# A change to a kernel

A Trainium2 kernel in raw Bass. Each change is traced through the code before it is run; then its result is given, and at the end why.

## The kernel

This version passes the check below. Parts that the changes do not touch are left out, as marked.

~~~python
from contextlib import ExitStack
import concourse.bass as bass
from concourse import mybir
P = 128
ALU = mybir.AluOpType
ACT = mybir.ActivationFunctionType
F32 = mybir.dt.float32
BF16 = mybir.dt.bfloat16
F16 = mybir.dt.float16
U16 = mybir.dt.uint16
F32R = mybir.dt.float32r
I8 = mybir.dt.int8
AX_X = mybir.AxisListType.X
B, TOK, D = 16, 256, 512
TT = TOK // P
KC = D // P
H0, DH0 = 16, 32
# ... lines 18 to 20 left out
GROUPS = H0 // 2
# ... lines 22 to 34 left out
def build(nc, t, out):
    ctx = ExitStack()
    def sb(stack, name, shape, dt=F32):
        return stack.enter_context(nc.sbuf_tensor(name, shape, dt))
    def ps(stack, name, shape, dt=F32):
        return stack.enter_context(nc.psum_tensor(name, shape, dt))
    def sem(name):
        return ctx.enter_context(nc.semaphore(name))
    with ctx:
# ... lines 44 to 142 left out
        def affine_dve(dst, bank, j, g, b, done):
            for c in range(2):
                k = 2 * j + c
                last = nc.vector.tensor_scalar(dst[:, k, :], bank[:, c * TOK:(c + 1) * TOK], g[:, k:k + 1],
                                               b[:, k:k + 1], ALU.mult, ALU.add)
# ... lines 148 to 157 stand in the diff
            return [f for fills in phases for g in range(GROUPS) for f in fills.get(g, [])]
        def both(*names):
            return [(n, j) for n in names for j in range(2)]
        P_A_FILLS = {0: both("hT@1"), 1: [("q1@1", 0)], 2: [("q1@1", 1)], 3: [("k1@1", 0)],
                     4: [("k1@1", 1)], 5: [("v1@1", 0)], 6: [("v1@1", 1)]}
        P_B_FILLS = {0: [("k2", 0)], 1: [("k2", 1)], 2: [("v2", 0)], 3: both("o1"),
                     5: both("h2T") + [("q2", 0)], 6: [("q2", 1)], 7: both("hT") + [("v2", 1)]}
        P_Y_FILLS = {1: [("k2", 0)], 2: [("k2", 1)], 3: both("o1"), 4: [("v2", 0)],
                     5: both("h2T") + [("q2", 0)], 6: [("q2", 1)], 7: [("v2", 1)]}
        P_Z_FILLS = {3: both("o2")}
        ORDER = {
            "first": both("hT@0", "q1@0", "k1@0", "v1@0") + listed(P_A_FILLS, P_B_FILLS),
            "loop": listed(PHASE2_FILLS, PHASE1_FILLS),
            "peeled": listed(PHASE2_FILLS, without(PHASE1_FILLS, "hT")),
# ... lines 172 to 179 stand in the diff
            bank = bank_of(stage, name, j)
            n = fills_of(stage, bank).index((name, j))
            if stage != "first":
                n += len(fills_of("first", bank))
                n += len(fills_of("loop", bank)) * (b if stage == "loop" else ROUNDS)
# ... lines 185 to 187 left out
        QUANTISED = ("q1", "k1", "v1", "q2", "k2", "v2")
        def kind_of(name):
            return name.split("@")[0]
        def quantised_before(stage, b, name, j):
            def those(s):
                return [f for f in ORDER[s] if kind_of(f[0]) in QUANTISED]
            n = those(stage).index((name, j))
            if stage != "first":
                n += len(those("first")) + len(those("loop")) * (b if stage == "loop" else ROUNDS)
# ... lines 197 to 199 left out
        class Phase:
            def __init__(self, a, n, stage, b, fills, q_at, v_at, o_fill=None, tiles=None):
                self.a, self.n, self.stage, self.b, self.fills = a, n, stage, b, fills
                self.q_at, self.v_at, self.o_fill = q_at, v_at, o_fill
                self.tiles = a if tiles is None else tiles
                self.ctx_at = {id(PHASE2_FILLS): 4, id(P_A_FILLS): 4, id(P_Y_FILLS): 0}.get(id(fills))
                self.ctx_seq = 0 if stage == "first" else b + 1
                self.early = ("o1", 1) in fills.get(3, [])
            def group(self, g):
                return GROUPS * self.n + g
            def steps(self, g):
                return self.fills.get(g, [])
        def at(stage, b, name, j):
# ... lines 213 to 219 stand in the diff
        TURNED = ("hT", "h2T")
        def turned_before(stage, b, name, j):
            def those(s, fills=None):
                return [f[0] for f in (ORDER[s] if fills is None else fills)
                        if f[1] == 0 and kind_of(f[0]) in TURNED]
            n = 0
            if stage != "first":
                n += len(those("first")) + len(those("loop")) * (b if stage == "loop" else ROUNDS)
# ... lines 228 to 231 left out
        W_CHUNKS = len(WEIGHTS) * KC
        STAGES = 2 * TT
        FIRST_CHUNKS = 3 * KC
        Q_FIRST, Q_LAST = 18, 18 + 12 * (ROUNDS + 1) + 6
        P_A = Phase(0, 0, "first", 0, P_A_FILLS, (3, 4), 6, None, 1)
        P_B = Phase(0, 1, "first", -1, P_B_FILLS, (9, 10), 12, ("first", 0, "o1", 1))
        TWO0 = Phase(1, 2, "loop", 0, {}, (Q_FIRST - 2, Q_FIRST - 1), Q_FIRST)
        P_Y = phase2("last", B - 2, 30, P_Y_FILLS)
        P_Z = Phase(1, 31, "last", B - 1, P_Z_FILLS, (Q_LAST - 2, Q_LAST - 1), Q_LAST, ("last", B - 1, "o2", 1), 0)
        def round_phases(stage, b):
            two_ = phase2(stage, b, 2 * b + 2, PHASE2_FILLS)
# ... lines 243 to 249 stand in the diff
        with ExitStack() as one:
            rows1 = sb(one, "rows1", [P, 2, D])
            rows.update({n: rows1[:, i] for i, n in enumerate(ROWS1)})
            w1 = {n: sb(one, "w_" + n, [P, 2, KC, D], F32R) for n in WEIGHTS}
            wo = [sb(one, f"w_a{i + 1}_wo", [P, KC, D]) for i in range(2)]
            x_in = sb(one, "x_in", [P, TT, D])
            ctx_in = sb(one, "ctx_in", [P, KC, TOK])
            x_bo = sb(one, "x_bo", [P, TT, D])
            x1 = sb(one, "x1", [P, TT, D])
            x2 = sb(one, "x2", [P, TT, D])
            xhat = sb(one, "xhat", [P, TT, D])
            turned = sb(one, "turned", [P, KC, TOK])
            hT = sb(one, "hT", [P, 2, KC, TOK], F32R)
            ctxT = sb(one, "ctxT", [P, 2, KC, TOK], F32R)
            oT = sb(one, "oT", [P, KC, TOK])
            qT = [sb(one, f"qT{i}", [P, KC, TOK], BF16) for i in range(2)]
            kT = [sb(one, f"kT{i}", [P, KC, TOK], BF16) for i in range(2)]
            vQ = [sb(one, f"vQ{i}", [P, TT, D], F16) for i in range(2)]
# ... lines 268 to 274 stand in the diff
            dsum = sb(one, "dsum", [P, 2, 4])
            rsum = sb(one, "rsum", [P, 2, 4])
            qk_scale4 = sb(one, "qk_scale4", [P, 2, 4])
            delta_w4 = sb(one, "delta_w4", [P, 2, 4])
            S = [ps(one, f"S{i}", [P, 2, 2, TOK]) for i in range(2)]
            O = [ps(one, f"O{i}", [P, 2, TOK]) for i in range(2)]
            PJ = [ps(one, f"PJ{i}", [P, 512]) for i in range(2)]
# ... lines 282 to 299 left out
            quantised = sem("quantised")
            scores_done = sem("scores_done")
            max_done = sem("max_done")
            bias_done = sem("bias_done")
            exp_done = sem("exp_done")
            dsum_done = sem("dsum_done")
# ... lines 306 to 312 stand in the diff
                i = c % STAGES
                if STAGES <= c < 2 * STAGES:
# ... lines 315 to 328 left out
            def chunks_beside(g):
                n = -(-(W_CHUNKS - FIRST_CHUNKS) // GROUPS)
# ... lines 331 to 341 left out
            def pe_fill(pe, where):
                stage, b, name, j = where
                kind = kind_of(name)
                bank = bank_of(stage, name, j)
                n = before(*where)
                if not (isinstance(n, int) and n == 0):
                    pe.wait_ge(pj_emptied[bank], n)
                if kind == "hT" or kind == "h2T":
                    seq = {"hT@0": 0, "hT@1": 1, "hT": b + 3, "h2T": b + 1}[name]
                    m = 0 if name == "hT@0" else (1 if name == "hT@1" else (ln_x(seq) if kind == "hT" else ln_x1(seq)))
                    pe.wait_ge(ln["xhat_done"], TT * (m + 1))
                    ins = transpose_chunks(PJ[bank], xhat, j)
                elif kind in ("o1", "o2"):
                    if stage == "first":
                        done = 1
                    elif name == "o2@15":
                        done = 32
                    elif stage == "last":
                        done = 30 if kind == "o1" else 31
                    else:
                        done = 2 * b + (2 if kind == "o1" else 3)
                    pe.wait_ge(oT_done, 2 * done)
                    if stage == "first":
                        pe.wait_ge(wo_loaded[0], 16)
                    ins = by_token(PJ[bank], wo[0 if kind == "o1" else 1], oT, j)
                else:
                    from_ctx = kind in ("k2", "v2")
                    if from_ctx:
                        pe.wait_ge(ctx_low_done, 2 * (1 if stage == "first" else b + 2))
                    else:
                        pe.wait_ge(turned_low_done, 2 * turned_before(*where))
                    w = "a" + kind[1] + "_w" + kind[0]
                    if stage == "first":
                        wait_weight(pe, w)
                    ins = (by_token_split if kind[0] == "v" else by_channel_split)(
                        PJ[bank], w1[w], ctxT if from_ctx else hT, j)
# ... lines 378 to 432 stand in the diff
                wait_filled(act, where)
                n = quantised_before(*where)
                if not (isinstance(n, int) and n < 2):
                    act.wait_ge(quantised, n - 1)
                d = DELTA[kind_of(name)]
                nc.scalar.activation(q8[:, bank, :], PJ[bank][:], ACT.Copy,
                                     scale=inv[:, d:d + 1]).then_inc(pj_emptied[bank], 1)
            def act_transposed(act, where):
# ... lines 441 to 443 left out
                if not (isinstance(n, int) and n == 0):
                    act.wait_ge(turned_low_done, 2 * n)
                i = "2" if kind_of(name) == "h2T" else "1"
                affine_act(turned, PJ[0], 0, cols[f"ln{i}_g"], cols[f"ln{i}_b"], pj_emptied[0])
                wait_emptied(act, where)
                nc.scalar.copy(hT[:, 0, 0:2, :], turned[:, 0:2, :]).then_inc(turned_high_done, 1)
            def wait_ctx(eng, ph, prev):
                eng.wait_ge(ctx_loaded, 16 * (ph.ctx_seq + 1))
                if prev is not None:
                    wait_filled(eng, at(prev.stage, prev.b, "v2", 1))
# ... lines 454 to 456 left out
            def act_exp(act, ph, g):
                n = ph.group(g)
                s = g % 2
                act.wait_ge(bias_done, n + 1)
                if not (isinstance(n, int) and n < 2):
                    act.wait_ge(prob_scaled, 4 * (n - 1))
                for i in range(4):
                    nc.scalar.activation(e[:, s, i, :], S[s][:, i // 2, i % 2, :], ACT.Exp, bias=bias[:, s, i:i + 1],
                                         scale=qk_scale[:, ph.a:ph.a + 1],
                                         accum_out=sums[:, s, i:i + 1]).then_inc(exp_done, 1)
            def act_oT(act, ph, half):
                act.wait_ge(pv_done, ph.group((half + 1) * GROUPS // 2))
                if half == 0 and ph.o_fill:
# ... lines 470 to 477 stand in the diff
            def transposed(ph, g, j):
                return [at(ph.stage, ph.b, n, i) for n, i in ph.steps(g)
                        if kind_of(n) in ("hT", "h2T") and i == j]
            def act_phase(act, ph, prev):
                for g in range(GROUPS):
# ... lines 483 to 504 stand in the diff
                return 0 if stage == "last" else int(name[1]) - 1
            def dve_widen(dve, where):
                stage, b, name, j = where
                bank = bank_of(stage, name, j)
                dst = DEST[kind_of(name)][tiles_of(stage, name)]
                dst = dst[:, j, :] if name[0] == "v" else dst[:, 2 * j:2 * j + 2, :].rearrange("p c n -> p (c n)")
                wait_emptied(dve, where)
                nc.vector.tensor_copy(dst, q8[:, bank, :]).then_inc(quantised, 1)
            def dve_transposed(dve, where):
                stage, b, name, j = where
                n = turned_before(stage, b, name, 0)
                wait_filled(dve, where)
                i = "2" if kind_of(name) == "h2T" else "1"
                affine_dve(turned, PJ[1], 1, cols[f"ln{i}_g"], cols[f"ln{i}_b"], pj_emptied[1])
                wait_emptied(dve, where)
                nc.vector.tensor_copy(hT[:, 0, 2:4, :], turned[:, 2:4, :]).then_inc(turned_high_done, 1)
                dve.wait_ge(turned_high_done, 2 * (n + 1))
                nc.vector.tensor_tensor(hT[:, 1], turned[:], hT[:, 0], ALU.subtract).then_inc(turned_low_done, 2)
            def dve_ctx(dve, ph, prev):
                wait_ctx(dve, ph, prev)
                nc.vector.tensor_copy(ctxT[:, 0, 2:4, :], ctx_in[:, 2:4, :]).then_inc(ctx_high_done, 1)
                dve.wait_ge(ctx_high_done, 2 * (ph.ctx_seq + 1))
                nc.vector.tensor_tensor(ctxT[:, 1, 2:4, :], ctx_in[:, 2:4, :], ctxT[:, 0, 2:4, :],
                                        ALU.subtract).then_inc(ctx_low_done, 1)
            def dve_max(dve, ph, g):
                dve.wait_ge(scores_done, ph.group(g) + 1)
                nc.vector.tensor_reduce(negmax[:, g % 2, :], S[g % 2][:].rearrange("p i q n -> p (i q) n"), AX_X,
                                        ALU.max, negate=True).then_inc(max_done, 1)
            def dve_probs(dve, ph, g, fills=()):
                n = ph.group(g)
                s = g % 2
                dve.wait_ge(dsum_done, n + 1)
                nc.vector.reciprocal(rsum[:, s, :], dsum[:, s, :]).then_inc(rsum_done, 1)
                for where in fills:
# ... lines 539 to 545 stand in the diff
            def dve_residual(dve, where):
                stage, b, name, j = where
                seq = {"first": 0, "last": B - 1 if name in ("o1", "o2@15") else B - 2}.get(
                    stage, b + 1 if name == "o1" else b)
                wait_filled(dve, where)
                if name == "o1":
# ... lines 552 to 561 left out
            def dve_ln_x1(dve, stage, b, m):
                for j in range(TT):
                    wait_emptied(dve, (stage, b, "o1", j))
                ln_stats(dve, ln, x1, m)
            def dve_phase(dve, ph, prev, nxt):
                for g in range(GROUPS):
# ... lines 568 to 586 stand in the diff
                    if ("o1", 1) in ph.steps(5):
                        if g == 6:
                            dve_ln_x1(dve, ph.stage, ph.b, ln_x1(ph.b + 1))
                        if g == 7:
                            ln_xhat(dve, ln, x1, xhat, ln_x1(ph.b + 1))
                    if ph.early and g == 4:
# ... lines 593 to 600 left out
                    elif ("hT", 1) in ph.steps(HT_AT):
                        if g == STATS_X_AT:
                            dve.wait_ge(x_loaded, 16 * (ph.b + 4))
                            ln_stats(dve, ln, x_in, ln_x(ph.b + 3))
                        if g == XHAT_X_AT:
# ... lines 606 to 613 stand in the diff
                                        ALU.mult).then_inc(bias_done, 1)
            def pool_dsum(pool, ph, g):
                pool.wait_ge(exp_done, 4 * (ph.group(g) + 1))
                nc.gpsimd.tensor_tensor(dsum[:, g % 2, :], sums[:, g % 2, :], delta_w4[:, ph.a, :],
                                        ALU.mult).then_inc(dsum_done, 1)
            def pool_x_bo(pool, b, j):
                if j == 0:
                    pool.wait_ge(x_loaded, 16 * (b + 1))
                ins = nc.gpsimd.tensor_tensor(x_bo[:, j, :], x_in[:, j, :], rows["a1_bo"], ALU.add)
                if j == TT - 1:
                    ins.then_inc(x_bo_done, 1)
            def pool_x1_bo(pool, b, j):
                if j == 0:
                    pool.wait_ge(x2_stored, 16 * b + 1)
                ins = nc.gpsimd.tensor_tensor(x2[:, j, :], x1[:, j, :], rows["a2_bo"], ALU.add)
# ... lines 629 to 635 stand in the diff
                                        ALU.subtract).then_inc(ctx_low_done, 1)
            def pool_phase(pool, ph, nxt):
                for g in range(GROUPS):
# ... lines 639 to 647 stand in the diff
                        wait_emptied(pool, ("first", 0, "o1", g - 5))
                        pool_x_bo(pool, 1, g - 5)
                    if g in (0, 1) and ph.a == 0 and ph.stage in ("loop", "peeled"):
                        if g == 0:
                            pool.wait_ge(ln["xhat_done"], TT * (ln_x1(ph.b + 1) + 1))
# ... lines 653 to 663 stand in the diff
                        ln_rstd(pool, ln, ln_x1(ph.b + 1))
                    if g == (5 if ph is P_B else STATS_X_AT) and ("hT", 1) in ph.steps(HT_AT):
                        ln_rstd(pool, ln, ln_x(ph.b + 3))
            DELTA = {"q1": 0, "k1": 1, "v1": 2, "q2": 4, "k2": 5, "v2": 6}
            DEST = {"q1": qT, "k1": kT, "v1": vQ, "q2": qT, "k2": kT, "v2": vQ}
            HEAVY0 = [("first", 0, n, j) for n in ("q1@0", "k1@0", "v1@0") for j in range(2)]
            with nc.Block() as block:
                @block.sync
                def _(sp):
# ... lines 673 to 697 left out
                        sp.wait_ge(w_low_done, W_CHUNKS)
                        sp.dma_start(x2[:], x_v[2]).then_inc(x_ahead_loaded, 16)
                        sp.dma_start(wo[1][:], w_view(t["a2_wo"])).then_inc(wo_loaded[1], 16)
# ... lines 701 to 716 stand in the diff
                            for what in (after or {}).get(g, []):
                                what()
                    def store(stage, b, name="o2"):
                        for j in range(TT):
                            wait_emptied(sp, (stage, b, name, j))
                        sp.dma_start(mid[B - 1 if name == "o2@15" else b], x2[:]).then_inc(x2_stored, 16)
# ... lines 723 to 729 left out
                    turn_phase(P_A, {
# ... lines 731 to 734 left out
                    with sp.Fori(0, ROUNDS) as b:
                        prev, two_, one_ = round_phases("loop", b)
                        b2, b3, ctx_done = sp.snap(b + 2), sp.snap(b + 3), sp.snap(2 * (b + 2))
                        turn_phase(two_, {5: [lambda: load_ctx(b2, ctx_done)]})
                        turn_phase(one_, {0: [lambda: load_x(b3, b3)], 6: [lambda: store("loop", b)]})
                    prev, two_, one_ = round_phases("peeled", ROUNDS)
# ... lines 741 to 747 left out
                def _(pool):
# ... lines 749 to 765 left out
                    with pool.Fori(0, ROUNDS) as b:
                        prev, two_, one_ = round_phases("loop", b)
                        pool_phase(pool, two_, one_)
                        pool_phase(pool, one_, phase2("loop", b + 1, 2 * b + 4, {}))
                    prev, two_, one_ = round_phases("peeled", ROUNDS)
# ... lines 771 to 775 left out
                def _(dve):
# ... lines 777 to 800 left out
                    dve_transposed(dve, ("first", 0, "hT@0", 1))
                    dve.wait_ge(x_loaded, 32)
                    ln_stats(dve, ln, x_in, 1)
# ... lines 804 to 810 stand in the diff
                        prev, two_, one_ = round_phases("loop", b)
                        dve_phase(dve, two_, prev, one_)
                        dve_phase(dve, one_, two_, phase2("loop", b + 1, 2 * b + 4, {}))
                    prev, two_, one_ = round_phases("peeled", ROUNDS)
                    dve_phase(dve, two_, prev, one_)
                    dve_phase(dve, one_, two_, P_Y)
                    dve_phase(dve, P_Y, one_, P_Z)
                    dve_phase(dve, P_Z, P_Y, None)
                    dve_drain(dve, P_Z)
                    for j in range(TT):
                        dve_residual(dve, ("last", B - 2, "o2@15", j))
                @block.scalar
                def _(act):
# ... lines 824 to 827 left out
                    act_transposed(act, ("first", 0, "hT@0", 0))
                    for where in HEAVY0:
                        act_quantise(act, where)
                    act_phase(act, P_A, None)
                    act_phase(act, P_B, P_A)
                    with act.Fori(0, ROUNDS) as b:
                        prev, two_, one_ = round_phases("loop", b)
                        act_phase(act, two_, prev)
                        act_phase(act, one_, two_)
                    prev, two_, one_ = round_phases("peeled", ROUNDS)
                    act_phase(act, two_, prev)
                    act_phase(act, one_, two_)
                    act_phase(act, P_Y, one_)
# ... lines 841 to 843 left out
                def _(pe):
                    pe.wait_ge(ident_ready, 1)
                    for j in range(2):
                        pe_fill(pe, ("first", 0, "hT@0", j))
                    for where in HEAVY0:
                        pe_fill(pe, where)
                    pe_scores(pe, P_A, 0)
                    pe_phase(pe, P_A, None, P_B)
                    pe_phase(pe, P_B, P_A, TWO0)
                    pe.wait_ge(quantised, Q_FIRST - 1)
                    pe.wait_ge(wo_loaded[1], 16)
                    with pe.Fori(0, ROUNDS) as b:
                        prev, two_, one_ = round_phases("loop", b)
                        pe_phase(pe, two_, prev, one_)
                        pe_phase(pe, one_, two_, phase2("loop", b + 1, 2 * b + 4, {}))
                    prev, two_, one_ = round_phases("peeled", ROUNDS)
                    pe_phase(pe, two_, prev, one_)
                    pe_phase(pe, one_, two_, P_Y)
                    pe_phase(pe, P_Y, one_, P_Z)
                    pe_phase(pe, P_Z, P_Y, None)
                    pe_drain(pe, P_Z)
                    for j in range(2):
                        pe_fill(pe, ("last", B - 2, "o2@15", j))
        HC = FC // 2
        PAIRS = H1 // 2
        with ExitStack() as both_halves:
# ... lines 870 to 876 left out
            stage = sb(both_halves, "stage", [P, 3, 1024])
            stage_up = stage[:, 0:2, :].rearrange("p s (g k n) -> p s g k n", g=2, k=KC)
            stage_down = stage[:, 2, :].rearrange("p (s d) -> p s d", s=2)
            base = sb(both_halves, "base", [P, TT, D])
# ... lines 881 to 894 left out
            AG = [ps(both_halves, f"AG{i}", [P, 512]) for i in range(2)]
            Y = [ps(both_halves, f"Y{i}", [P, 512]) for i in range(2)]
# ... lines 897 to 901 left out
            def feed_forward_half(half, attends, tag, first_half):
# ... lines 903 to 989 left out
                def pe_project(pe, b, name, j):
# ... lines 991 to 994 left out
                    if name == "v":
                        ins = by_token_split(AG[j], w2["Wv"], parts4, j)
                    else:
                        ins = by_channel_split(AG[j], w2["W" + name], parts4, j)
                    ins.then_inc(ag_filled[j], 1)
                def pe_up(pe, b, f):
                    j = f % 2
                    if attends and first(b) and f < 2:
                        pe.wait_ge(first_half.ag_emptied[j], first_half.fills)
# ... lines 1004 to 1007 left out
                    for g in range(2):
                        for k in range(KC):
                            ins = split_matmul(AG[j][:, g * TOK:(g + 1) * TOK], lambda l: up[:, f, l, k, g, :],
                                               lambda r: h3_parts[:, r, k, :], k == 0, k == KC - 1)
                    ins.then_inc(ag_filled[j], 1)
                def pe_down(pe, b, f):
# ... lines 1014 to 1022 left out
                    for tt in range(TT):
                        ins = split_matmul(Y[tt][:], lambda l: mid_parts[:, f % 2, l, tt * P:(tt + 1) * P],
                                           lambda r: down[:, f, r, :], f == 0, f == HC - 1)
                    ins.then_inc(down_done, 1)
                def pe_scores4(pe, s, p):
# ... lines 1028 to 1033 left out
                    for qt in range(TT):
                        for i in range(2):
                            r = DH1 * i
                            ins = nc.tensor.matmul(X4[i][:, qt, :], q4T[r:r + DH1, p, qt * P:(qt + 1) * P],
                                                   k4T[r:r + DH1, p, :], start=True, stop=True)
                            if qt == TT - 1:
                                ins.then_inc(scores4_done, 1)
                def pe_transpose4(pe, s, p):
                    for h in (2 * p, 2 * p + 1):
                        pe.wait_ge(exp4_done, TT * (H1 * s + h + 1))
                        for qt in range(TT):
                            for kc in range(TT):
                                ins = nc.tensor.transpose(X4[h % 2][:, kc, qt * P:(qt + 1) * P],
                                                          e4[:, h % 2, qt, kc * P:(kc + 1) * P], ident[:])
                        ins.then_inc(probs4_transposed, 1)
                def pe_pv4(pe, s, p):
# ... lines 1050 to 1054 left out
                    for kc in range(TT):
                        for i in range(2):
                            h = 2 * p + i
                            ins = nc.tensor.matmul(O4[p // 2][i * DH1:(i + 1) * DH1, (p % 2) * TOK:(p % 2 + 1) * TOK],
                                                   v4[:, kc, h * DH1:(h + 1) * DH1], p4T[:, i, kc, :],
                                                   start=(kc == 0), stop=(kc == TT - 1))
                    ins.then_inc(pv4_done, 1)
                def pe_back4(pe, s):
                    pe.wait_ge(oT4_done, 2 * (s + 1))
                    for qt in range(TT):
                        for p in range(PAIRS):
                            ins = nc.tensor.transpose(O4[qt][:, p * P:(p + 1) * P],
                                                      oT4[:, p, qt * P:(qt + 1) * P], ident[:])
                        ins.then_inc(back4_done, 1)
# ... lines 1069 to 1164 left out
                def act_w2_high(act, i):
                    w, k, raw = w2_piece(i)
                    act.wait_ge(w2_staged[i % 2], 16 * (i // 2 + 1))
                    if attends:
                        for j in range(2):
                            act.wait_ge(first_half.ag_filled[j], first_half.fills - 1)
# ... lines 1171 to 1198 left out
                def act_h3_high(act, b):
# ... lines 1200 to 1205 left out
                    elif attends:
                        act.wait_ge(first_half.ag_filled[1], first_half.fills - 2)
# ... lines 1208 to 1217 left out
                def act_k(act, b):
# ... lines 1219 to 1221 left out
                    for c in range(2):
                        ins = nc.scalar.activation(k_outT[:, c, :], AG[0][:, c * TOK:(c + 1) * TOK],
                                                   ACT.Identity, bias=cols["bk"][:, c:c + 1])
                    ins.then_inc(ag_emptied[0], 1)
# ... lines 1226 to 1230 left out
                def act_q(act, b):
                    act.wait_ge(ag_filled[0], fill2(b, "q") + 1)
                    for c in range(2):
                        ins = nc.scalar.activation(q4T[:, c, :], AG[0][:, c * TOK:(c + 1) * TOK],
                                                   ACT.Identity, bias=bq_scaled[:, c:c + 1], scale=SCALE1)
                    ins.then_inc(ag_emptied[0], 1)
                def act_exp4(act, s, p):
                    for h in (2 * p, 2 * p + 1):
# ... lines 1239 to 1241 left out
                        for qt in range(TT):
                            nc.scalar.activation(e4[:, h % 2, qt, :], X4[h % 2][:, qt, :], ACT.Exp,
                                                 bias=negmax4[:, h % 2, qt:qt + 1],
                                                 accum_out=sums4[:, qt, h:h + 1]).then_inc(exp4_done, 1)
# ... lines 1246 to 1251 left out
                def act_oT4(act, s):
                    act.wait_ge(pv4_done, PAIRS * s + 2)
                    act.wait_ge(h4_filled[1], s + 2 if not (isinstance(s, int) and s == B - 1) else B)
# ... lines 1255 to 1354 left out
                def dve_h3_parts(dve, b):
# ... lines 1356 to 1361 left out
                    elif attends:
                        dve.wait_ge(first_half.ag_filled[1], first_half.fills - 2)
# ... lines 1364 to 1384 left out
                def dve_k(dve, b):
# ... lines 1386 to 1388 left out
                    for c in range(2, 4):
                        ins = nc.vector.tensor_scalar(k_outT[:, c, :], AG[1][:, (c - 2) * TOK:(c - 1) * TOK],
                                                      cols["bk"][:, c:c + 1], None, ALU.add)
                    ins.then_inc(ag_emptied[1], 1)
# ... lines 1393 to 1397 left out
                def dve_q(dve, b):
                    dve.wait_ge(ag_filled[1], fill2(b, "q") + 1)
                    for c in range(2, 4):
                        ins = nc.vector.tensor_scalar(q4T[:, c, :], AG[1][:, (c - 2) * TOK:(c - 1) * TOK],
                                                      cols["bq"][:, c:c + 1], SCALE1, ALU.add, ALU.mult)
                    ins.then_inc(ag_emptied[1], 1)
# ... lines 1404 to 1411 left out
                def dve_oT4(dve, s):
                    dve.wait_ge(pv4_done, PAIRS * (s + 1))
                    dve.wait_ge(h4_filled[1], s + 2 if not (isinstance(s, int) and s == B - 1) else B)
                    nc.vector.tensor_copy(oT4[:, 2:4, :], O4[1][:].rearrange("p (h n) -> p h n", h=2)).then_inc(
                        oT4_done, 1)
                def dve_result(dve, s):
# ... lines 1418 to 1420 left out
                    for qt in range(TT):
                        dve.wait_ge(back4_done, TT * s + qt + 1)
# ... lines 1423 to 1426 left out
                    for qt in range(TT):
                        dve.wait_ge(normed, TT * s + qt + 1)
                        nc.vector.tensor_tensor(res[:, qt, :], res[:, qt, :], x3_bv[:, qt, :], ALU.add).then_inc(
                            res_done, 1)
                def dve_x3(dve, b):
# ... lines 1432 to 1439 left out
                    for j in range(TT):
                        nc.vector.tensor_tensor(x3[:, j, :], Y[j][:], base[:, j, :], ALU.add).then_inc(x3_done, 1)
# ... lines 1442 to 1514 left out
                def pool_base(pool, b):
                    pool.wait_ge(y_loaded, 16 * (b + 1))
                    pool.wait_ge(x3_done, TT * b)
                    for j in range(TT):
                        ins = nc.gpsimd.tensor_tensor(base[:, j, :], y_in[:, j, :], rows["ff_b2"], ALU.add)
                    ins.then_inc(base_ready, 1)
# ... lines 1521 to 1532 left out
                def pool_x3_bv(pool, s):
# ... lines 1534 to 1536 left out
                    for j in range(TT):
                        ins = nc.gpsimd.tensor_tensor(x3_bv[:, j, :], x3[:, j, :], rows["bv"], ALU.add)
                    ins.then_inc(x3_bv_done, 1)
# ... lines 1540 to 1576 left out
                def sync(sp, ahead=False):
# ... lines 1578 to 1581 left out
                        def load_base(b):
                            sp.dma_start(base[:], part[b]).then_inc(base_ready, 16)
# ... lines 1584 to 1832 left out
~~~

## The check

Each version is built for the chip and then run in the instruction-level simulator with its race detector on. The run must end, and the outputs must be finite and agree with the reference within bounds. A version can fail by a data race, a semaphore race, a deadlock, NaN or inf, wrong values, a read of memory that it has not written, or a refusal by the build. The simulator fills memory that was never written with NaN and refuses most reads of bytes that still belong to an earlier tile.

## Change 1, to the kernel above

~~~diff
--- before.py
+++ after.py
@@ -148,10 +148,10 @@
             last.then_inc(done, 1)
         PHASE2_FILLS = {0: [("q1", 0)], 1: [("q1", 1)], 2: [("k1", 0)], 3: [("k1", 1)],
                         4: [("o1", 0)], 5: [("o1", 1)], 6: [("v1", 0)], 7: [("v1", 1)]}
-        PHASE1_FILLS = {0: [("h2T", 0), ("h2T", 1), ("k2", 0)], 1: [("q2", 0)], 2: [("q2", 1)], 3: [("k2", 1)],
+        PHASE1_FILLS = {0: [("k2", 0)], 1: [("h2T", 0), ("h2T", 1), ("k2", 1)], 2: [("q2", 0)], 3: [("q2", 1)],
                         4: [("o2", 0)], 5: [("o2", 1)], 6: [("v2", 0)], 7: [("hT", 0), ("hT", 1), ("v2", 1)]}
         HT_AT = 7
-        STATS_X_AT, XHAT_X_AT = 3, 5
+        STATS_X_AT, XHAT_X_AT = 4, 5
         def without(fills, *names):
             return {g: [f for f in fs if f[0] not in names] for g, fs in fills.items()}
         def listed(*phases):
@@ -172,8 +172,9 @@
             "last": listed(P_Y_FILLS, P_Z_FILLS) + both("o2@15"),
         }
         ROUNDS = B - 3
+        PAIR_BUFS = 4
         def bank_of(stage, name, j):
-            return 1 - j if name == "q2" else j
+            return 1 - j if name == "q2" and stage in ("first", "last") else j
         def fills_of(stage, bank):
             return [f for f in ORDER[stage] if bank_of(stage, *f) == bank]
         def before(stage, b, name, j):
@@ -213,7 +214,7 @@
             return (stage, b, name, j)
         def phase2(stage, b, n, fills, o_stage=None):
             base = 18 + 12 * (b if stage == "loop" else ROUNDS if stage == "peeled" else ROUNDS + 1)
-            return Phase(1, n, stage, b, fills, (base - 4, base - 2), base, (stage, b, "o1", 1))
+            return Phase(1, n, stage, b, fills, (base - 3, base - 2), base, (stage, b, "o1", 1))
         def phase1(stage, b, n, fills):
             base = 18 + 12 * (b if stage == "loop" else ROUNDS)
             return Phase(0, n, stage, b, fills, (base + 3, base + 4), base + 6, (stage, b, "o2", 1))
@@ -243,7 +244,7 @@
             fills = PHASE1_FILLS if stage == "loop" else without(PHASE1_FILLS, "hT")
             one_ = phase1(stage, b, 2 * b + 3, fills)
             if stage == "loop":
-                prev = Phase(0, 2 * b + 1, "loop", b - 1, PHASE1_FILLS, None, 18 + 12 * b - 6, one_.o_fill)
+                prev = Phase(0, 2 * b + 1, "loop", b - 1, PHASE1_FILLS, None, 18 + 12 * b - 6, ("loop", b - 1, "o2", 1))
             else:
                 prev = phase1("loop", b - 1, 2 * b + 1, PHASE1_FILLS)
             return prev, two_, one_
@@ -268,7 +269,7 @@
             q8 = sb(one, "q8", [P, 2, D], I8)
             e = sb(one, "e", [P, 2, 4, TOK])
             pq = sb(one, "pq", [P, 2, 4, TOK], F16)
-            pT = sb(one, "pT", [P, 2, 4 * TT, P], F16)
+            pT = sb(one, "pT", [P, PAIR_BUFS, 4 * TT, P], F16)
             negmax = sb(one, "negmax", [P, 2, 4])
             bias = sb(one, "bias", [P, 2, 4])
             sums = sb(one, "sums", [P, 2, 4])
@@ -306,7 +307,7 @@
             rsum_done = sem("rsum_done")
             prob_scaled = sem("prob_scaled")
             turn_due = sem("turn_due")
-            probs_turned = [sem(f"probs_turned{i}") for i in range(2)]
+            probs_turned = [sem(f"probs_turned{i}") for i in range(PAIR_BUFS)]
             pv_done = sem("pv_done")
             oT_done = sem("oT_done")
             def stage_of(c):
@@ -378,55 +379,53 @@
                 ins.then_inc(pj_filled[bank], 1)
             def pe_scores(pe, ph, g):
                 pe.wait_ge(quantised, ph.q_at[g // (GROUPS // 2)])
-                if not (isinstance(ph.n, int) and ph.n == 0 and g < 2):
-                    pe.wait_ge(exp_done, 4 * (ph.group(g) - 1))
+                if not (isinstance(ph.n, int) and ph.n == 0 and g == 0):
+                    pe.wait_ge(exp_done, 4 * ph.group(g))
+                for qt in range(TT):
+                    for i in range(4):
+                        r = DH0 * i
+                        ins = nc.tensor.matmul(S[i // 2][:, i % 2, qt, :],
+                                               qT[ph.tiles][r:r + DH0, g // 2, qt * P:(qt + 1) * P],
+                                               kT[ph.tiles][r:r + DH0, g // 2, :], start=True, stop=True)
+                        if qt == TT - 1 and i % 2:
+                            ins.then_inc(scores_done, 1)
+            def turned_count(ph, g):
+                return 16 * (GROUPS // PAIR_BUFS * ph.n + g // PAIR_BUFS + 1)
+            def pe_pv(pe, ph, g):
                 for i in range(2):
-                    h = 2 * g + i
-                    r = DH0 * (h % 4)
-                    for qt in range(TT):
-                        ins = nc.tensor.matmul(S[g % 2][:, i, qt, :],
-                                               qT[ph.tiles][r:r + DH0, h // 4, qt * P:(qt + 1) * P],
-                                               kT[ph.tiles][r:r + DH0, h // 4, :], start=True, stop=True)
-                ins.then_inc(scores_done, 1)
-            def turned_count(ph, g, groups_back=0):
-                n = GROUPS // 2 * ph.n + g // 2 + 1 - groups_back // 2
-                return 16 * n
-            def pe_pv(pe, ph, g):
-                pe.wait_ge(probs_turned[g % 2], turned_count(ph, g))
+                    pe.wait_ge(probs_turned[(g + i) % PAIR_BUFS], turned_count(ph, g + i))
                 if g == 0:
                     pe.wait_ge(quantised, ph.v_at)
                 half = g // (GROUPS // 2)
                 if g % (GROUPS // 2) == 0 and not (isinstance(ph.n, int) and ph.n == 0):
                     pe.wait_ge(oT_done, 2 * ph.n + half - 1)
-                for i in range(2):
-                    h = 2 * g + i
-                    r = DH0 * (h % 4)
-                    for kc in range(TT):
+                for kc in range(TT):
+                    for i in range(4):
+                        h = 2 * g + i
+                        r = DH0 * i
+                        c = 4 * (i % 2) + kc
                         ins = nc.tensor.matmul(O[half][r:r + DH0, (h // 4) % 2, :],
                                                vQ[ph.tiles][:, kc, h * DH0:(h + 1) * DH0],
-                                               pT[:, g % 2, 4 * i + kc:4 * i + kc + 3:2, :], start=(kc == 0),
+                                               pT[:, (g + i // 2) % PAIR_BUFS, c:c + 3:2, :], start=(kc == 0),
                                                stop=(kc == TT - 1))
-                ins.then_inc(pv_done, 1)
+                        if kc == TT - 1 and i % 2:
+                            ins.then_inc(pv_done, 1)
             def pe_phase(pe, ph, prev, nxt):
                 for g in range(GROUPS):
-                    if g + 1 < GROUPS:
-                        pe_scores(pe, ph, g + 1)
-                    elif nxt:
-                        pe_scores(pe, nxt, 0)
-                    fills = ph.steps(g)
-                    for name, j in fills:
-                        if kind_of(name) in ("hT", "h2T"):
-                            pe_fill(pe, at(ph.stage, ph.b, name, j))
-                    if g >= 3:
-                        pe_pv(pe, ph, g - 3)
-                    elif prev:
-                        pe_pv(pe, prev, g + GROUPS - 3)
-                    for name, j in fills:
-                        if kind_of(name) not in ("hT", "h2T"):
-                            pe_fill(pe, at(ph.stage, ph.b, name, j))
+                    if g % 2:
+                        if g + 1 < GROUPS:
+                            pe_scores(pe, ph, g + 1)
+                        elif nxt:
+                            pe_scores(pe, nxt, 0)
+                        if g >= 5:
+                            pe_pv(pe, ph, g - 5)
+                        elif prev:
+                            pe_pv(pe, prev, g + GROUPS - 5)
+                    for name, j in ph.steps(g):
+                        pe_fill(pe, at(ph.stage, ph.b, name, j))
             def pe_drain(pe, ph):
-                for g in range(3):
-                    pe_pv(pe, ph, g + GROUPS - 3)
+                for g in (4, 6):
+                    pe_pv(pe, ph, g)
             def act_quantise(act, where):
                 stage, b, name, j = where
                 bank = bank_of(stage, name, j)
@@ -470,8 +469,8 @@
                     wait_filled(act, ph.o_fill)
                 nc.scalar.activation(oT[:, 2 * half:2 * half + 2, :], O[half][:], ACT.Copy,
                                      scale=wv_scale[:, ph.a:ph.a + 1]).then_inc(oT_done, 1)
-            def late(ph, prev, g):
-                p, s = (ph, g - 1) if g else (prev, GROUPS - 1)
+            def late(ph, prev, g, by=1):
+                p, s = (ph, g - by) if g >= by else (prev, g + GROUPS - by)
                 if p is None:
                     return []
                 return [at(p.stage, p.b, n, j) for n, j in p.steps(s) if kind_of(n) not in ("hT", "h2T")]
@@ -483,22 +482,19 @@
                     if ph is P_A:
                         for c in chunks_beside(g):
                             act_weight_high(act, c)
+                    if prev and g in (0, 4):
+                        act_oT(act, prev, g // 4)
+                    act_exp(act, ph, g)
                     for where in late(ph, prev, g):
                         if kind_of(where[2]) in QUANTISED:
                             act_quantise(act, where)
-                    if g == 7:
-                        act_oT(act, ph, 0)
-                    if g == 3 and prev:
-                        act_oT(act, prev, 1)
                     for where in transposed(ph, g, 0):
                         act_transposed(act, where)
                     if g == ph.ctx_at:
                         act_ctx_high(act, ph, prev)
-                    act_exp(act, ph, g)
             def act_drain(act, ph):
-                for where in late(None, ph, 0):
-                    act_quantise(act, where)
-                act_oT(act, ph, 1)
+                for half in range(2):
+                    act_oT(act, ph, half)
             def tiles_of(stage, name):
                 if name in ("q1@0", "k1@0", "v1@0"):
                     return 1
@@ -539,7 +535,7 @@
                     dve_widen(dve, where)
                 dve.wait_ge(rsum_done, n + 1)
                 if not (isinstance(n, int) and n < 2):
-                    dve.wait_ge(probs_turned[s], turned_count(ph, g, 2))
+                    dve.wait_ge(probs_turned[(g - 2) % PAIR_BUFS], turned_count(ph, g - 2))
                 for i in range(4):
                     nc.vector.tensor_scalar(pq[:, s, i, :].bitcast(U16), e[:, s, i, :], rsum[:, s, i:i + 1], WMAX,
                                             ALU.mult, ALU.min).then_inc(prob_scaled, 1)
@@ -568,19 +564,20 @@
                     if ph is P_A:
                         for c in chunks_beside(g):
                             dve_weight_low(dve, c)
-                    if g + 1 < GROUPS:
-                        dve_max(dve, ph, g + 1)
-                    elif nxt:
-                        dve_max(dve, nxt, 0)
-                    for where in transposed(ph, g, 1):
-                        dve_transposed(dve, where)
-                    if g == ph.ctx_at:
-                        dve_ctx(dve, ph, prev)
-                    fills = [f for f in late(ph, prev, g) if kind_of(f[2]) in QUANTISED]
+                    fills = [f for f in late(ph, prev, g, 2) if kind_of(f[2]) in QUANTISED]
                     if g:
                         dve_probs(dve, ph, g - 1, fills)
                     elif prev:
                         dve_probs(dve, prev, GROUPS - 1, fills)
+                    into, m = (ph, g + 1) if g + 1 < GROUPS else (nxt, 0)
+                    if g % 2 and into:
+                        dve_max(dve, into, m)
+                    for where in transposed(ph, g, 1):
+                        dve_transposed(dve, where)
+                    if g % 2 and into:
+                        dve_max(dve, into, m + 1)
+                    if g == ph.ctx_at:
+                        dve_ctx(dve, ph, prev)
                     for where in late(ph, prev, g):
                         if kind_of(where[2]) not in QUANTISED:
                             dve_residual(dve, where)
@@ -606,8 +603,6 @@
                             ln_xhat(dve, ln, x_in, xhat, ln_x(ph.b + 3))
             def dve_drain(dve, ph):
                 dve_probs(dve, ph, GROUPS - 1)
-                for where in late(None, ph, 0):
-                    dve_widen(dve, where)
             def pool_bias(pool, ph, g):
                 pool.wait_ge(max_done, ph.group(g) + 1)
                 nc.gpsimd.tensor_tensor(bias[:, g % 2, :], negmax[:, g % 2, :], qk_scale4[:, ph.a, :],
@@ -629,7 +624,7 @@
                 if j == TT - 1:
                     ins.then_inc(x1_bo_done, 1)
             def pool_beside_max(pool, ph, g):
-                pool.wait_ge(prob_scaled, 4 * (ph.group(g) - 1))
+                pool.wait_ge(prob_scaled, 4 * ph.group(g))
             def pool_ctx_low(pool, ph):
                 pool.wait_ge(ctx_high_done, 2 * (ph.ctx_seq + 1))
                 nc.gpsimd.tensor_tensor(ctxT[:, 1, 0:2, :], ctx_in[:, 0:2, :], ctxT[:, 0, 0:2, :],
@@ -639,9 +634,9 @@
                     if ph.ctx_at is not None and g == ph.ctx_at + 1:
                         pool_beside_max(pool, ph, g)
                         pool_ctx_low(pool, ph)
-                    if ph.a == 1 and (ph.early or ("o1", 1) in ph.steps(5)) and g in (2, 3):
+                    if ph.a == 1 and (ph.early or ("o1", 1) in ph.steps(5)) and g in (1, 3):
                         pool_beside_max(pool, ph, g)
-                        pool_x1_bo(pool, ph.b, g - 2)
+                        pool_x1_bo(pool, ph.b, g // 2)
                     if ph is P_Z and g in (6, 7):
                         pool_x1_bo(pool, ph.b, g - 6)
                     if ph is P_B and g in (5, 6):
@@ -653,11 +648,14 @@
                         else:
                             pool_beside_max(pool, ph, g)
                         pool_x_bo(pool, ph.b + 2, g)
+                    if g % 2:
+                        pool_dsum(pool, ph, g)
                     if g + 1 < GROUPS:
                         pool_bias(pool, ph, g + 1)
                     elif nxt:
                         pool_bias(pool, nxt, 0)
-                    pool_dsum(pool, ph, g)
+                    if g % 2 == 0:
+                        pool_dsum(pool, ph, g)
                     if g == 6 and ("o1", 1) in ph.steps(5):
                         ln_rstd(pool, ln, ln_x1(ph.b + 1))
                     if g == 4 and ph.early:
@@ -701,16 +699,17 @@
                     def turn_probs(ph, g):
                         n = ph.group(g)
                         if isinstance(n, int):
-                            made, used = 4 * (n + 1), n - 1
+                            made, used = 4 * (n + 1), n - PAIR_BUFS + 1
                         else:
-                            made, used = sp.snap(4 * (n + 1)), sp.snap(n - 1)
+                            made, used = sp.snap(4 * (n + 1)), sp.snap(n - PAIR_BUFS + 1)
                         sp.wait_ge(prob_scaled, made)
                         sp.sem_inc(turn_due, 1)
-                        if not (isinstance(n, int) and n < 2):
+                        if not (isinstance(n, int) and n < PAIR_BUFS):
                             sp.wait_ge(pv_done, used)
                         sp.sem_inc(turn_due, 1)
-                        sp.dma_start_transpose(pT[:, g % 2], pq[:, g % 2].rearrange("p j n -> p (j n)")).then_inc(
-                            probs_turned[g % 2], 16)
+                        sp.dma_start_transpose(pT[:, g % PAIR_BUFS],
+                                               pq[:, g % 2].rearrange("p j n -> p (j n)")).then_inc(
+                            probs_turned[g % PAIR_BUFS], 16)
                     def turn_phase(ph, after=None):
                         for g in range(GROUPS):
                             turn_probs(ph, g)
@@ -804,7 +803,8 @@
                     ln_xhat(dve, ln, x_in, xhat, 1)
                     for where in HEAVY0:
                         dve_widen(dve, where)
-                    dve_max(dve, P_A, 0)
+                    for g in range(2):
+                        dve_max(dve, P_A, g)
                     dve_phase(dve, P_A, None, P_B)
                     dve_phase(dve, P_B, P_A, TWO0)
                     with dve.Fori(0, ROUNDS) as b:
~~~

### Trace

1. The hunks, in order.
   - PHASE1_FILLS: h2T moves to step 1 with k2 j=1, q2 to steps 2 and 3. STATS_X_AT becomes 4.
   - PAIR_BUFS = 4. bank_of swaps q2 banks only in "first" and "last".
   - phase2's q_at becomes (base-3, base-2). The loop `prev` gets its own o_fill.
   - pT gets 4 buffers, and probs_turned becomes 4 semaphores.
   - pe_scores does two groups per call, into S[0] and S[1]. pe_pv does two groups. pe_phase works on odd g. pe_drain covers 4 and 6.
   - late gets `by`. act_oT moves to g 0 and 4 of the next phase, and act_exp comes before the quantise.
   - dve_probs wait, dve_phase order, dve_drain.
   - pool_beside_max count, pool_x1_bo steps, pool_dsum before pool_bias on odd g. turn_probs indices. The initial dve_max runs for groups 0 and 1.

2. Quantised counts. "first" has q1,k1,v1@0 (6), q1,k1,v1@1 (6), and P_B k2 x2, v2 j0, q2 x2, v2 j1 (6), so 18. A loop round is PHASE2 q1,q1,k1,k1,v1,v1 then PHASE1 k2,k2,q2,q2,v2,v2. For round b's phase 2, base=18+12b. The previous PHASE1 order puts k2 at base-6 and base-5+1, that is counts base-5 and base-4; q2 j0 is count base-3, q2 j1 base-2, v2 base-1 and base. q_at (base-3, base-2) needs q2 j0 in the first half: count base-3. This matches. Before the change q2 came before the last k2, so k2 j1 was base-2; now k2 j1 is earlier. For TWO0, (16,17): P_B order k2,k2,v2,q2,q2,v2 gives q2 j0=16, q2 j1=17, v2 j1=18. P_Y: b=B-2=14 with stage "last" gives base 18+12*14=186 and q_at (183,184), following PHASE1 of the peeled round, whose six quantised end at 186. P_Z uses Q_LAST=18+168+6=192: P_Y counts k2 187,188, v2 189, q2 190,191, v2 192; q_at (190,191). All match.

3. Does q2 or k2 overwrite tiles that an earlier score still reads? qT[1] is written in phase 1 (odd n), whose scores use qT[0]; two_'s scores used tile 1 and their last pair is issued at two_ g=5. q2 widening is much later. In PHASE2, q1 at g=0 writes qT[0]; prev phase 1's last score pair (g 6) is issued at prev g=5. q1 is widened behind dve_probs at g=2, which follows scores complete through several maxima. This closes through exp and dsum dependencies.

4. vQ. v1 fills sit at steps 6 and 7 of two_, and late(by=2) widens them at one_ g=0 and 1. v_at for one_ is base+6. The reader of old vQ[0] is prev's pv, drained at two_ g=1 and g=3 (pairs 4 and 6). Widening comes later than that through PE's issue of the v fill. The v2 fill at one_ 6 writes vQ[1]; two_'s pv ends at one_ g=3. Closed.

5. pe_phase timing against DVE. At g=7 PE issues pe_scores(nxt,0), waiting quantised q_at[0]=base-3 for two_. This is q2 j0, filled at PE step 2 and widened at step 4. For one_, q_at (base+3, base+4): q1 j0, q1 j1, k1 j0 (base+3), k1 j1 (base+4). k1 j0 fills at step 2 and widens at 4; k1 j1 fills at 3 and widens at 5. Needed at 7 and at one_ g=3. Closed.
   P_B q_at (9,10): HEAVY0 6, then q1@1 7,8, k1@1 9,10, filled by step 4 and widened by DVE step 6. v_at=12: v1@1 j1 fills at P_A step 6 and widens at P_B step 0. P_B pv(0) is at P_B g=5. Closed. P_A v_at=6 is met by HEAVY0.

6. pe_pv waits. At g=5, pe_pv(ph,0) waits probs_turned[0], [1]. turned_count(ph,g)=16*(2n+g//4+1). For g=0, n=0: 16. For g=4: 32. The next phase's g=0 gives 48. Increments on semaphore g%4 are two per phase, so the counts agree. pe_pv(ph,2) at g=7; pairs 4 and 6 at next g=1 and 3. In pe_pv, g+i never crosses a phase.

7. pT index. Old: `4 * i + kc` for i in 0..1, stepping 2. New c=4*(i%2)+kc, buffer (g+i//2)%4. Heads h=2g+i, r=DH0*i, with g even so h%4=i. O column (h//4)%2 = (g//2)%2 is unchanged. Both pv increments come at kc=1, i=1 and i=3. Group g's heads are i 0,1 (kc=1 is issued after all kc=0), so the first increment covers group g. In the accumulation groups, four heads sit in different quadrants r=0,32,64,96 of one bank, and the bits are per bank × quadrant; kc=0 start and kc=1 stop in one quadrant do not interleave with another column region. Row tiles: pT and vQ have K=128, so a full row. Legal.

8. Scores. S is [P,2,2,TOK] fp32: 4 KiB, two banks, S[i] using [i'%2] as one 2 KiB bank. The contraction slice is r:r+32, so four row tiles run concurrently. New outputs: i=0 to S[0][:,0], i=1 to S[0][:,1], i=2 to S[1][:,0], i=3 to S[1][:,1]. Each row tile has its own bank, and all cover 128 partitions. Between qt=0 and qt=1 of one i the row tile is the same. Different row tiles never share a bank here. Head of i: group g+i//2, i%2 is the position within the group. ACT reads S[s][:, i//2, i%2] with s=g%2: head i//2, qt i%2. Agreed. qT chunk g//2: for g even, h//4=g//2. Increments at i=1 and i=3 for qt=1: group g's work is i 0 and 1, complete by program order of matmuls. scores_done totals two per call. Closed.

9. Scores release. exp_done>=4*group(g) with g even means all exps of earlier groups are done, both S free. Did DVE's max read finish? exp depends on bias_done, which depends on max_done. Closed. For P_A g=0 there is no wait; P_A g=2 waits 8.

10. negmax and bias reuse. dve_max(into, m) and m+1 run at odd g: at g=1, maxima 2 and 3 write negmax[0] and [1]. Who reads negmax? pool_bias(0) and pool_bias(1). max(2) waits scores_done>=3, from pe_scores(2), which waits exp_done>=8, which needs bias 0 and 1 done. Closed. pool_bias(2) writes bias[0], read by exp(0): max_done 3 implies exp_done 8. Closed.
    max(m+1) at g=7 has into=nxt, m=0: max(nxt,1). Closed for count: scores_done is group+1.

11. DVE order at g=1: dve_probs(0) with fills, then max 2. Is there a cycle? PE scores(2) needs exp(0), exp(1). exp(1) waits bias 2, needs max 2 count, made by the initial loop, and sums reuse prob_scaled only for n>=2. Exp(2) waits prob_scaled>=4 = probs(0), done at DVE g=1. Exp(3) needs prob_scaled 8: probs(1), at DVE g=2, which needs dsum_done 2 from pool g=1. Pool g=0: pool_bias(1), then dsum(0) (exp 4). Pool g=1: dsum(1) first (exp 8), then bias(2), which needs max 3, needing scores after exp 8. Good. Pool g=2: bias(3) then dsum(2).
    Pool's sums/dsum reuse: dsum(2) writes dsum[0], read by reciprocal(0); dsum(2) waits exp_done 12 (exp(2)), which waited prob_scaled 4, after reciprocal(0). Closed. ACT's exp(2) writing sums[0] read by dsum(0): prob_scaled 4 follows dsum_done 1. Closed.

12. pool_beside_max now waits 4*group(g), i.e. probs through g-1. At g=1 that is probs(0), DVE g=1. At g=3 probs(2), DVE g=3: needs dsum(2) from pool g=2, issued before. Closed. P_A ctx_at=4, so g=5 waits probs(4), dsum(4) from pool g=4. Closed. P_Y ctx_at 0, so g=1. Before pool's dsum(1), only probs(0) needed. In loop `g in (0,1)` with a=0: g=1 waits probs(0). Fine.

13. late(by=2) widening against PE. DVE widens in dve_probs at g from step g-2 fills, between reciprocal and the scaled write. PE's next fill in the same bank waits pj_emptied, incremented by ACT quantise. ACT at step g runs exp(g) then quantises step g-1. exp(g) needs prob_scaled of g-2, from DVE step g-1, whose fills are step g-3, quantised at ACT step g-2. Closed. Quantise itself waits quantised>=n-1, widening of fill n-2, reuse of q8. Does q8's bank match that distance? Loop order alternates banks j=0,1; q2 in the loop is now j so k2 0,1,q2 0,1,v2 0,1 alternate. First: k2 0,1,v2 0,q2 j0 bank 1, q2 j1 bank 0, v2 1: 0,1,0,1,0,1. Alternates. Last P_Y: the same. P_A: alternates. Good.

14. Can ACT wait on a widening that is too late? In loop step 0 of PHASE1 k2 j0, quantised at ACT g=1, n-1 means v1 j0 (two_ step 6) widened at DVE one_ g=0. Step 1 k2 j1: ACT g=2, needs v1 j1 widened at DVE g=1. Fill f at step s is quantised at ACT s+1 and needs fill step s-2 or earlier widened at DVE ≤ s. P_B: q2 steps 5,6, v2 step 7, before 2; fill q2 j0 (step 5) needs k2 j1 (step 2). v2 j1 (step 7): ACT TWO0 g=0..., late g=0 takes step 7 of prev, n-2 = q2 j0 (step 5, DVE g=7), available. P_Y the same. P_A: 1..6. ACT quantise comes after exp(g): exp(g) waits probs(g-2) at DVE g-1. Closed.

15. PJ order on transposes. In loop step 1, PE issues scores(2), pv, then h2T j0,j1, then k2 j1. h2T j0 in bank 0 waits pj_emptied[0] of k2 j0 (quantised at ACT g=1 after exp(1)). ACT then act_transposed at g=1, after late quantise. DVE at g=1: probs(0), max(2), dve_transposed, max(3). dve_transposed waits h2T j1 filled, bank 1 emptied of v1 j1: quantised at ACT one_ g=0. PE step 1 precedes h2T with scores(2), which need exp(1): bias(1) from max(nxt,1) at DVE two_ g=7. And pv(prev, 4) at PE g=1 waits probs_turned for groups 4, 5 of prev. Good, and v/oT: `g % 4 == 0` → half=1, oT_done>=2n+0, n=prev.n: i.e. 2*prev.n activations: both halves of phase prev.n-1. Done by ACT at prev.g 0 and 4. Closed. xhat for h2T: ln_x1's xhat is made at DVE two_ g=7. pool rstd at g=6. Fine.

16. act_oT(prev,0) at ACT g=0 waits pv_done >= prev group(4): pairs 0,2 of prev, PE at prev g=5,7. PE prev g=7 issues scores(nxt,0) before pv(2); pv(2) needs turned 2,3. Closed. act_oT(prev,1) at ACT g=4, before exp(4), waits pv_done group(8): PE g=3 of the next phase, pair 6, needs turned(prev 7): probs(prev,7) at DVE g=0. PE g=3: scores(4) waits exp(3), ACT g=3. Closed. PE fills of o at step 4 wait oT_done 2*done: loop o1, done=2b+2, needs the oT of phase n=2b+1, both halves: ACT two_ g=4. PE's step 4 o1: after ACT g=4. oT(…,1) at g=4 waits only PE g=3. Closed.
    P_B o1 at step 3 (both): done=1, oT_done>=2, from ACT g=4 of P_B with prev=P_A. PE step 3 order: scores(4), pv(P_A,6), then o1 fills at PE step 3, waiting ACT g=4's act_oT. ACT reaching g=4 needs ACT g=3: exp(3), late step 2. exp(3) needs prob_scaled of group 1: DVE g=2. ACT g=4's oT needs pv from PE g=3, issued before o1. Closed. Before o1, ACT g=4 has nothing else from PE step 3; DVE g=3 max(4) needs scores(4), issued. DVE g=4: late residual for o1 step 3 by 1. `early` g==4 lns. Closed as well.

17. o_fill in act_oT: oT half 0 overwritten while o reads it. Loop ACT two_ g=0: act_oT(prev,0) with prev.o_fill = ("loop", b-1,"o2",1), the o2 of round b-1, PE prev phase step 5, reading oT of the previous phase. Fixed name for that round is correct. act_oT(two_,0) at one_ g=0 waits o1 of round b, step 5 of two_. act_oT(one_,0) at next two_ g=0. For b=0, prev stands for P_B, o_fill should be ("first",0,"o1",1), while ("loop",-1,"o2",1) gives a wait count: loop fills before it in bank 1, n = index + first count + loop count*(-1). Loop bank 1 fills: q1,k1,o1,v1,h2T,k2,q2,o2,v2(hT j1 before v2): q1,k1,o1,v1,h2T,k2,q2,o2,hT,v2 = 10, o2 index 7. So it equals first total minus 3 for before-count, filled minus 2. First bank 1 for P_B's tail: k2 j1, o1 j1, h2T j1, q2 j0, hT j1, v2 j1 (q2 j0 in bank 1). The fill o2 maps three from the end: q2 j0, later than o1 j1. The wait is stronger, met by PE's P_B step 5. Closed.
    Half 1 has no o_fill wait but follows half 0 on ACT.
    Bank-0 totals for prev waits: wait_ctx uses v2 j=1, the last fill, in bank 1: same position. Closed.

18. P_Y and P_Z: P_Y o1 at step 3, done=30, oT_done>=60: phases 0..29, the last being one_ peeled n=29; ACT P_Y g=4. Same pattern as step 16. P_Z o2 at step 3, done=31, likewise. act_oT(P_Y,0) at P_Z g=0 has o_fill ("last",B-2,"o1",1), and the drain act_oT(P_Z,0) uses ("last",B-1,"o2",1). P_Z is built with b=B-1, and o2 fill stage last position by index; consistent. The pe_drain pair 6 needs turned P_Z 7 from dve_drain. Good. The drain of act: half 0 pv_done group(4), met at PE P_Z g=5,7.
    P_A to P_B: act_oT(P_A,0) at P_B g=0, P_A.o_fill None. pe_pv(P_B,0) waits oT_done>=2*1+0-1=1 at g=5. Closed.

19. O bank. pv half 0 of phase n, waits oT_done>=2n-1: half 0 of n-1 copied. Half 1 waits 2n. Closed.

20. pq reuse: probs(g) writes pq[g%2], transposed by group g-2; wait probs_turned[(g-2)%4] at turned_count(ph,g-2). For g=0: g-2=-2, (-2)%4=2, -2//4=-1, so 16*(2n+0): semaphore 2 at the end of phase n-1 has 2n increments. Agreed. For g=1: -1%4=3. Good. pT reuse: turn(n) waits pv_done>=n-3, covering group n-4. Group n-4's pv: pT[n%4]. For n=4, pv_done>=1: PE g=5, pe_pv(0). That pv waits turned 0,1. PE g=5 first does scores(6), needing exp(5), done at ACT g=5, needing probs(3). probs(4) at DVE g=5 is not waiting for turn(4). probs(5) at DVE g=6 needs turn(3). probs(6) needs turn(4), at DVE g=7. DVE g=5 max(6) needs PE g=5 scores(6), needs exp(5), needs bias(5) max(5), and prob_scaled 16, probs(3) at DVE g=4. Closed. pv increment count order: a first increment at i=1 covers group g fully. probs(5) before pv(0)? No need.

21. pv_done first increment, semaphore counting and the DMA. Two DMAs in flight on one probs_turned semaphore: turn(n) and turn(n+4). turn(n+4) waits pv_done>=n+1, following the full wait on turn(n). Closed. The DVE wait on semaphore (g-2)%4 can then only see its own. The transposes are all on SP.

22. x1_bo at steps 1 and 3. pool_x1_bo(b,0) waits x2_stored 16b+1, and reads x1, written by o1 residuals at DVE step 5,6 of two_; x1 at g 1 is the previous round's? For ph.a==1 phases with `("o1",1) in steps(5)`, at g=1 x1 holds the prior round's x1 for o2 in the next phase1? ph.b's o2 belongs to context b, o2 fill "loop", b is in one_, while o1 of round b produces seq b+1. So x2 = x1(seq b)+bo must be read at two_ g=1 and 3, before o1 residual at g=5. The old pair was 2 and 3, the writer is later and its x1_bo_done wait is unseen here; the last stays at j=1. x2 release: store of the previous round, one_ step 6, waits for o2 residual of DVE g=5 and 6. SP issues the store after turn g=6 of one_. The pool wait at two_ g=1 needs x2_stored only. The store DMA needs pj_emptied by residual at DVE g=6. No cycle. At ph.early P_Y the same, residual by DVE g=4 writes x1 after x1_bo g=3. P_B is a=0, not included.

23. STATS_X_AT=4: the stats of x_in at DVE g=4 and pool ln_rstd at g=4, then xhat at g=5. ln_stats for x must not clash with other users; h2T's xhat now is read by PE at step 1. XHAT_X at DVE g=5 overwrites xhat, read by h2T j1 transposes of step 1, which DVE's own dve_transposed awaited at g=1 for bank 1 only; j0 comes before j1 on PE in order. pool_rstd at g=4 follows dsum(4) and waits stats; DVE g=4 runs probs(3), stats, after max none. Then pool bias(5) comes before it, max(5) done at DVE g=3. DVE g=5 first probs(4) needs dsum(4), issued before rstd. xhat at the end of g=5 needs rstd. Closed. P_B: pool's own 5 versus DVE's STATS_X_AT branch `elif`; P_B is `early`, and early lns at g==4 are separate, its x stats in left-out lines 593 to 600. If these use STATS_X_AT at 3→4 they still precede pool 5. P_B is early with DVE x1 at 4 likewise; unseen.

24. pool x_bo at one_ g 0, 1 waits xhat_done for x1, made at two_ g=7: fine. It writes x_bo, read by o1 residual at two_. x_in is loaded at one_ g=0 by load_x(b3), which must follow x_bo's read of x_in? pool_x_bo(ph.b+2) reads x_in seq b+2 while SP loads seq b+3 at g=0; the guard inside load_x (left out) waits presumably on x_bo_done. SP after turn(one_,0) waits x_bo_done from pool g=1. Pool g=1's x_bo waits prob_scaled for probs(0) at DVE g=1, and DVE g=1 probs(0) needs the turn of group -2, already issued. SP then blocks only until then. STATS at 4 waits x_loaded. Closed on printed lines.

25. h2T's hT write hazard: dve/act_transposed overwrite hT (high part), read by v1 fill j1 (two_ step 7). act_transposed at g=1 awaits h2T j0 filled, which follows v1 on PE in order. hT is then read by q2 at steps 2,3; the next hT at step 7. `turned` reuse waits turned_low_done. k2 reads ctxT: at two_ g=4 ctx high waits prev v2. Fine. P_A ctx at 4, P_B k2 step 0. Fine. ctx pool low at g=5 waits probs(4). PE k2 j0 at one_ step 0. Closed.

26. pT growth: 2 more × 8 × 128 × 2 B = 4096 B per partition. Printed "one" tiles, the [P, 2, 4] ones aside: rows1 4096; w1 [2,4,512]*4=16384 each, and WEIGHTS six → 98304; wo 16384; x_in 4096, ctx_in 4096, x_bo, x1, x2, xhat 16384; turned 4096; hT 8192; ctxT 8192; oT 4096; qT,kT 4096+4096... each [4,256]*2=2048, four make 8192; vQ 2×2048=4096; q8 1024; e 8192; pq 4096; pT 8192. Sum: 4096+98304+16384+8192+16384+4096+16384+4096+8192+4096+1024+8192+4096+8192 = 201728. Limit is about 208 KiB; about 11,000 remain for columns and rows outside, unprinted, so no total can be formed.

27. DVE engine self-order: probs' tensor_scalar reads rsum after a wait; unchanged. dve_drain no longer widens: P_Z has no step-6/7 quantised fills. P_Z g=0,1 widen P_Y's q2 j1 (6) and v2 (7). pe_scores(P_Z,0) needs 190 at P_Y g=7: q2 j0 step 5, widened at DVE g=7 inside probs(6), before max(P_Z,0). pe_scores(P_Z,4) needs 191. For PE P_Y g=7, PE's q2 j1 fill at step 6 is done earlier. Closed. TWO0 the same at g=7. But `pe.wait_ge(quantised, Q_FIRST - 1)` = 17 before the loop: the 17th widening is at DVE TWO0 g=0, in the loop, inside probs(P_B,7) after its reciprocal. It needs dsum(7): exp(P_B,7), from scores issued at P_B g=5. DVE reaches it after max(TWO0,0), max(TWO0,1) at g=7, whose scores PE issued at P_B g=7. ACT quantises step 6 at P_B g=7. Probs' fills precede the pq wait. Met, no cycle.

28. Forecast. The riskiest new access is four concurrent row tiles writing PSUM, closed by `S[i // 2][:, i % 2, qt, :]` giving each its own bank, with `exp_done` at 4*group for reuse. Slot counts, semaphores and phase boundaries agree. The remaining doubt is the unprinted SBUF total and left-out LayerNorm lines. The expectation is a pass.

Verdict before the run: it passes the check (chance of passing: 77 in 100).

### Result

The version failed with a data race.

~~~text
RaceCondition: Single-core race (core 0)
WRITE(vQ1) without proper synchronization with prior op READ(vQ1) which is PE instruction #397, but this WRITE is only synchronized with PE instructions through #396.
Prior Instruction I-3480 :  PE Matmult wait:S[probs_turned3]>=32 out=[dt.float32@O1_set+256:[[512, 32], [1, 256]]] in=[dt.float16@pT_set+2048:[[4096, 128], [256, 2], [1, 128]], dt.float16@vQ1_set+384:[[1024, 128], [1, 32]]] start_tensor_calc=True stop_tensor_calc=False tile_size=(128, 32) tile_position=(0, 0) 
Current Instruction I-1268 : DVE TensorCopy wait:S[pj_emptied0]>=10 out=[dt.float16@vQ1_set:[[1024, 128], [1, 512]]] in=[dt.int8@q8_set:[[1024, 128], [1, 512]]]  update:S[quantised]++1
~~~

## Why change 1 failed

Another version passed the same check. Against the failing version:

~~~diff
--- before.py
+++ after.py
@@ -160,8 +160,8 @@
             return [(n, j) for n in names for j in range(2)]
         P_A_FILLS = {0: both("hT@1"), 1: [("q1@1", 0)], 2: [("q1@1", 1)], 3: [("k1@1", 0)],
                      4: [("k1@1", 1)], 5: [("v1@1", 0)], 6: [("v1@1", 1)]}
-        P_B_FILLS = {0: [("k2", 0)], 1: [("k2", 1)], 2: [("v2", 0)], 3: both("o1"),
-                     5: both("h2T") + [("q2", 0)], 6: [("q2", 1)], 7: both("hT") + [("v2", 1)]}
+        P_B_FILLS = {0: [("k2", 0)], 1: [("k2", 1)], 3: both("o1"),
+                     5: both("h2T", "q2"), 6: [("v2", 0)], 7: both("hT") + [("v2", 1)]}
         P_Y_FILLS = {1: [("k2", 0)], 2: [("k2", 1)], 3: both("o1"), 4: [("v2", 0)],
                      5: both("h2T") + [("q2", 0)], 6: [("q2", 1)], 7: [("v2", 1)]}
         P_Z_FILLS = {3: both("o2")}
@@ -174,7 +174,7 @@
         ROUNDS = B - 3
         PAIR_BUFS = 4
         def bank_of(stage, name, j):
-            return 1 - j if name == "q2" and stage in ("first", "last") else j
+            return 1 - j if name == "q2" and stage == "last" else j
         def fills_of(stage, bank):
             return [f for f in ORDER[stage] if bank_of(stage, *f) == bank]
         def before(stage, b, name, j):
@@ -236,7 +236,7 @@
         Q_FIRST, Q_LAST = 18, 18 + 12 * (ROUNDS + 1) + 6
         P_A = Phase(0, 0, "first", 0, P_A_FILLS, (3, 4), 6, None, 1)
         P_B = Phase(0, 1, "first", -1, P_B_FILLS, (9, 10), 12, ("first", 0, "o1", 1))
-        TWO0 = Phase(1, 2, "loop", 0, {}, (Q_FIRST - 2, Q_FIRST - 1), Q_FIRST)
+        TWO0 = Phase(1, 2, "loop", 0, {}, (Q_FIRST - 3, Q_FIRST - 2), Q_FIRST)
         P_Y = phase2("last", B - 2, 30, P_Y_FILLS)
         P_Z = Phase(1, 31, "last", B - 1, P_Z_FILLS, (Q_LAST - 2, Q_LAST - 1), Q_LAST, ("last", B - 1, "o2", 1), 0)
         def round_phases(stage, b):
@@ -850,7 +850,7 @@
                     pe_scores(pe, P_A, 0)
                     pe_phase(pe, P_A, None, P_B)
                     pe_phase(pe, P_B, P_A, TWO0)
-                    pe.wait_ge(quantised, Q_FIRST - 1)
+                    pe.wait_ge(quantised, Q_FIRST - 2)
                     pe.wait_ge(wo_loaded[1], 16)
                     with pe.Fori(0, ROUNDS) as b:
                         prev, two_, one_ = round_phases("loop", b)
~~~

The message's writer is the widening of v2 j=0 for the first round. In "first", bank 0 fills run hT@0, q1@0, k1@0, v1@0, hT@1, q1@1, k1@1, v1@1, k2, v2, so v2 j=0 is the tenth, matching `pj_emptied0>=10`.

The reader uses pT buffer 2 and vQ1 offset 384, that is h=12, first matmul of `pe_pv(P_A, 6)`. P_A and v2 share tile 1.

`P_B_FILLS` has `2: [("v2", 0)]`, but the new `pe_phase` issues `pe_pv(prev, g + GROUPS - 5)` for pair 6 only at g=3, after that fill. DVE widens the step-2 fill at g=4 through `late(ph, prev, g, 2)`. Its latest PE ordering there is likely max(5)'s wait on `scores_done`, from the scores issued just before that pv; this fits "through #396" with reader #397.

Before the change, group 7 was consumed at g=2, ahead of the non-transposed fills, so the PJ chain ordered the write.

Hunk 1 moves v2 j=0 to step 6, after pair 6 on PE. This cures it: `pj_filled`, then `pj_emptied`, now follow the last read.

The deciding rule is the message's: a write must be ordered after the prior read. The Trainium skill's overview says engines run in parallel and unsynchronised access is a real hazard. A chip could compute with overwritten V values; whether timing hides it was not run.

The trace in hindsight. Step 4 went wrong. It closed vQ with "The v2 fill at one_ 6 writes vQ[1]; two_'s pv ends at one_ g=3", and checked only loop phases. P_B has its own table, where v2 j=0 is at step 2, before the pair issued at g=3. Step 2 had even written the order "k2,k2,v2,q2,q2,v2", and step 5 visited P_B only for whether `q_at` and `v_at` were reached, never for overwriting tile 1.

Printed code showed it: P_A is built with tiles 1, v2 belongs to the a=1 tile, `P_B_FILLS` puts ("v2", 0) at 2, and `pe_pv(pe, prev, g + GROUPS - 5)` gives pair 6 at g=3. Step 13 traced the delayed widening only against PJ and q8 reuse. `dve_widen` has no wait on `pv_done` of its own, and the latest transpose DVE has waited for by then, that of P_B group 0, covers only `pv_done` 5, short of pair 6. So only the PE issue order of the v2 fill could protect vQ here.

Step 14 also misplaces k2 j1 of P_B at step 2, where `P_B_FILLS` has it at step 1 and v2 j0 at step 2; its conclusion about q8 stands. Step 28 then repeated step 4's error by saying that the phase boundaries agree.

The trace named no second fault.

To carry over. When consumers are delayed or paired into later steps, recheck each phase's own fill table, prologue and tail included: every fill that overwrites a shared operand tile must be issued on PE after the last matmul reading the old contents, if only the fill's semaphore chain orders the write.
